# A change to a kernel

A Trainium2 kernel in Tile. Each change is traced through the code before it is run; then its result is given, and at the end why.

## The inputs

The reference program's inputs, by name, type and shape:

~~~text
L0_attn_hidden_states: float32 [2, 1024, 256]
L0_attn_Wqkv_w: float32 [4096, 256]
L0_attn_Wqkv_b: float32 [4096]
L0_attn_lambda_q1: float32 [128]
L0_attn_lambda_k1: float32 [128]
L0_attn_lambda_q2: float32 [128]
L0_attn_lambda_k2: float32 [128]
L0_attn_subln_w: float32 [256]
L0_attn_out_w: float32 [256, 2048]
L0_attn_out_b: float32 [256]
L0_ffn_W1: float32 [1024, 256]
L0_ffn_W2: float32 [256, 1024]
L0_ffn_W3: float32 [1024, 256]
L1_attn_Wq: float32 [256, 256]
L1_attn_bq: float32 [256]
L1_attn_Wk: float32 [256, 256]
L1_attn_bk: float32 [256]
L1_attn_Wv: float32 [256, 256]
L1_attn_bv: float32 [256]
L1_attn_Wo: float32 [256, 256]
L1_attn_bo: float32 [256]
L1_ffn_w12: float32 [8, 256, 256]
L1_ffn_w3: float32 [8, 256, 128]
L1_ffn_router_w: float32 [8, 256]
L1_ffn_expert_bias: float32 [8]
L1_ffn_sw1: float32 [1024, 256]
L1_ffn_sw2: float32 [1024, 256]
L1_ffn_sw3: float32 [256, 1024]
~~~

## The kernel

This version passes the check below. Parts that the changes do not touch are left out, as marked.

~~~python
import math
from collections import deque
from contextlib import ExitStack
from functools import partial
import concourse.bass as bass
import concourse.tile as tile
from concourse import mybir
from concourse.masks import make_identity
from concourse._compat import with_exitstack
F32 = mybir.dt.float32
F32R = mybir.dt.float32r
U32 = mybir.dt.uint32
BF16 = mybir.dt.bfloat16
AF = mybir.ActivationFunctionType
ALU = mybir.AluOpType
AX = mybir.AxisListType
PSUM = bass.MemoryType.PSUM
P = 128
B, S, D = 2, 1024, 256
NT = B * S
NCH = NT // P
NB = NT // 512
CB = S // P
EPS = 1e-5
NEG = -1.0e30
G = 4
HD = 128
LAMBDA_INIT = 0.8 - 0.6 * math.exp(-0.3 * 1)
QSCALE = HD ** -0.5
FF = 1024
NF = FF // P
NH, DH = 16, 16
NTL = 2
RD = 4 * DH
RS = 126
RM = RS + 2
HQ = 4
E = 8
NS = 2 * NT // P + E - 1
def spread(main, *others):
    n = len(main)
    done = [0] * len(others)
    for i, step in enumerate(main):
        step()
        for j, o in enumerate(others):
            want = (i + 1) * len(o) // n
            while done[j] < want:
                o[done[j]]()
                done[j] += 1
@with_exitstack
def block_kernel(ctx: ExitStack, tc: tile.TileContext, t: dict, out: bass.AP):
    nc = tc.nc
    const = ctx.enter_context(tc.tile_pool(name="const", bufs=1))
    xpool = ctx.enter_context(tc.tile_pool(name="xpool", bufs=1))
    xtp = ctx.enter_context(tc.tile_pool(name="xtp", bufs=4))
    small = ctx.enter_context(tc.tile_pool(name="small", bufs=4))
    wf = ctx.enter_context(tc.tile_pool(name="wf", bufs=1))
    psum = {}
    def banks(stack, name, wide, tags):
        pool = stack.enter_context(tc.tile_pool(name=name, bufs=1, space=PSUM))
        psum.update(pool=pool, wide=wide, bank=(8 - 2 * wide) // len(tags))
        psum.update(tags=tags, next=0)
    def ps_wide(name):
        return psum["pool"].tile([P, 2, 512], F32, tag="s", name=name, bufs=psum["wide"])
    def ps_bank(name, tag=None):
        if tag is None:
            tag = psum["tags"][psum["next"] % len(psum["tags"])]
            psum["next"] += 1
        return psum["pool"].tile([P, 512], F32, tag=tag, name=name, bufs=psum["bank"])
    xs = [xpool.tile([P, D], F32, tag=f"x{c}", name=f"x{c}") for c in range(NCH)]
    def load_x(chunks):
        for c in chunks:
            nc.sync.dma_start(out=xs[c], in_=t["x"][c * P : (c + 1) * P, :])
    load_x(range(4))
    ctx.enter_context(tc.manual_schedule(engines={mybir.EngineType.PE}))
    ident = const.tile([P, P], F32, tag="ident", name="ident")
    make_identity(nc, ident)
    mask_qk = const.tile([P, P], F32, tag="mask_qk", name="mask_qk")
# ... lines 79 to 83 left out
    mask_kq = const.tile([P, P], F32, tag="mask_kq", name="mask_kq")
# ... lines 85 to 89 left out
    neg_half = const.tile([P, 2], F32, tag="neg_half", name="neg_half")
    nc.gpsimd.memset(neg_half, -0.5)
    def load(pool, shape, src, name, tag=None, bufs=None):
        w = pool.tile(shape, F32, tag=tag or name, name=name, bufs=bufs)
        nc.sync.dma_start(out=w, in_=src)
        return w
    def rsqrt(dst, src, scale, n):
        nc.gpsimd.tensor_scalar(dst, src, scale, EPS, ALU.mult, ALU.add)
        nc.gpsimd.tensor_tensor(dst, dst, neg_half[:, :n], ALU.pow)
    def layernorm(xc, dst=None):
        st = small.tile([P, 6], F32, tag="ln_st", name="ln_st")
        nc.vector.bn_stats(st, xc)
        mv = small.tile([P, 2], F32, tag="ln_mv", name="ln_mv")
        nc.vector.bn_aggr(mv, st)
        rs = small.tile([P, 1], F32, tag="ln_rs", name="ln_rs")
        rsqrt(rs, mv[:, 1:2], 1.0, 1)
        nc.vector.tensor_scalar(
            xc if dst is None else dst, xc, mv[:, 0:1], rs, ALU.subtract, ALU.mult
        )
    def transposed(blk):
        xt = xtp.tile([P, 2, 512], F32, tag="xt", name=f"xt{blk}")
        pt = ps_wide("pxt")
        for kc in range(2):
# ... lines 113 to 121 left out
    def project(dst, w, cols, xt):
        for kc in range(2):
            nc.tensor.matmul(
                dst, lhsT=w[:, kc, cols], rhs=xt[:, kc, :], start=kc == 0, stop=kc == 1
            )
    l0 = ExitStack()
    banks(l0, "ps0", 2, ["po", "m"])
    wgp = l0.enter_context(tc.tile_pool(name="wgp", bufs=2))
    l0c = l0.enter_context(tc.tile_pool(name="l0c", bufs=1))
    qkv = l0.enter_context(tc.tile_pool(name="qkv", bufs=2))
    wk = l0.enter_context(tc.tile_pool(name="wk", bufs=2))
    def load_group(g, queue=nc.sync):
        wg = wgp.tile([P, 2, 1024], F32, tag="wg", name=f"wg{g}")
        queue.dma_start(out=wg, in_=t["wqkv"][g])
        return wg
# ... lines 137 to 148 left out
    bqs = l0c.tile([P, 16], F32, tag="bqs", name="bqs")
    nc.vector.tensor_scalar(bqs, bqk[:, :16], QSCALE, None, ALU.mult)
    lprod = l0c.tile([P, 2, HD], F32, tag="lprod", name="lprod")
    nc.vector.tensor_tensor(lprod, lam4[:, 0:2, :], lam4[:, 2:4, :], ALU.mult)
    lsum = l0c.tile([P, 2], F32, tag="lsum", name="lsum")
    nc.vector.tensor_reduce(lsum, lprod, AX.X, ALU.add)
    lexp = l0c.tile([P, 2], F32, tag="lexp", name="lexp")
    nc.scalar.activation(lexp, lsum, AF.Exp)
    neglam = l0c.tile([P, 1], F32, tag="neglam", name="neglam")
# ... lines 158 to 167 left out
    def hadamard_w2():
        raw = qkv.tile([P, NF, D], F32, tag="w", name="w2raw")
        nc.sync.dma_start(out=raw, in_=t["w2"].rearrange("(c p) n -> p c n", p=P))
        tmp = qkv.tile([P, NF, D], F32, tag="w", name="w2tmp")
        dst = wf.tile([P, NF, D], F32, tag="wc", name="w2h")
        def step(f2):
            pw = ps_bank("pw2", "m")
            for i in range(2):
                nc.tensor.matmul(
                    pw[:, i * D : (i + 1) * D], lhsT=had, rhs=raw[:, 2 * f2 + i, :],
                    start=True, stop=True,
                )
            nc.scalar.copy(
                tmp[:, 2 * f2 : 2 * f2 + 2, :].rearrange("p c n -> p (c n)"), pw
            )
            if f2 == NF // 2 - 1:
                butterflies()
        def butterflies():
            src, to = tmp, dst
            for h in (1, 2, 4):
                sv = src.rearrange("p (a two h) n -> p a two (h n)", two=2, h=h)
                tv = to.rearrange("p (a two h) n -> p a two (h n)", two=2, h=h)
                nc.gpsimd.tensor_tensor(tv[:, :, 0], sv[:, :, 0], sv[:, :, 1], ALU.add)
                nc.gpsimd.tensor_tensor(tv[:, :, 1], sv[:, :, 0], sv[:, :, 1], ALU.subtract)
                src, to = to, src
        return dst, [partial(step, f2) for f2 in range(NF // 2)]
    def l0_block(g, b):
        blk = dict(g=g, b=b, q=[[None, None], [None, None]], k=[None, None], v=[None, None])
        def q_step(n, hh, m):
            if m == 0:
                blk["q"][n][hh] = qkv.tile(
                    [P, 2, 512], F32, tag=f"q{n}", name=f"q{g}{b}{n}{hh}", bufs=(4, 2)[n]
                )
            i = 2 * hh + m
            pq = ps_bank("pq", "m")
            project(pq, wgs[g], bass.ts(i, P), xts[2 * b + n])
            nc.scalar.activation(
                blk["q"][n][hh][:, m, :], pq, AF.Identity,
                bias=bqs[:, 4 * g + i : 4 * g + i + 1], scale=QSCALE,
            )
        def k_step(n, m):
            if m == 0:
                blk["k"][n] = qkv.tile([P, 2, 512], F32, tag=f"k{n}", name=f"k{g}{b}{n}", bufs=2 - n)
            pk = ps_bank("pk", "m")
            project(pk, wgs[g], bass.ds(512 + m * P, P), xts[2 * b + n])
            j = 16 + 2 * g + m
            nc.vector.tensor_scalar(
                blk["k"][n][:, m, :], pk, bqk[:, j : j + 1], None, ALU.add
            )
        def v_step(n, half):
            if half == 0:
                blk["v"][n] = qkv.tile([P, 4, D], F32, tag=f"v{n}", name=f"v{g}{b}{n}", bufs=2 - n)
# ... lines 220 to 229 left out
            )
        def half(n):
            return [
                partial(q_step, n, 0, 0), partial(k_step, n, 0), partial(q_step, n, 0, 1),
                partial(k_step, n, 1), partial(v_step, n, 0), partial(q_step, n, 1, 0),
                partial(q_step, n, 1, 1), partial(v_step, n, 1),
            ]
        blk["steps"] = [half(0), half(1)]
        return blk
    def l0_step(blk, qi, hh, pair):
# ... lines 240 to 243 left out
        ssum = small.tile([P, 2], F32, tag="ssum", name="ssum")
        def scores(m):
            sc = ps_wide("sc")
            scf = sc.rearrange("p a n -> p (a n)")
            for k0 in range(0, w, 512):
                k1 = min(k0 + 512, w)
                nc.tensor.matmul(
                    scf[:, k0:k1], lhsT=blk["q"][n][hh][:, m, bass.ts(qi % 4, P)],
                    rhs=blk["k"][k0 // 512][:, m, : k1 - k0], start=True, stop=True,
                )
            nc.vector.tensor_tensor(
                scf[:, w - P : w], scf[:, w - P : w], mask_qk, ALU.add
            )
            nm = small.tile([P, 1], F32, tag="nm", name="nm")
            nc.vector.tensor_reduce(nm, scf[:, :w], AX.X, ALU.max, negate=True)
            e = wk.tile([P, S], F32, tag=f"e{m}", name=f"e{m}", bufs=3 - m)
            nc.scalar.activation(
                e[:, :w], scf[:, :w], AF.Exp, bias=nm, accum_out=ssum[:, m : m + 1]
            )
            hold["e"].append(e)
            if m == 1:
                es = hold["e"]
                rr = small.tile([P, 2], F32, tag="rr", name="rr")
                nc.vector.reciprocal(rr, ssum)
                cf = small.tile([P, 1], F32, tag="cf", name="cf")
                nc.vector.tensor_scalar(
                    cf, ssum[:, 0:1], neglam, rr[:, 1:2], ALU.mult, ALU.mult
                )
                nc.vector.tensor_copy(pair["r1"][:, hh : hh + 1], rr[:, 0:1])
                nc.vector.scalar_tensor_tensor(
                    es[0][:, :w], es[1][:, :w], cf, es[0][:, :w], ALU.mult, ALU.add
                )
        def turn(half):
# ... lines 277 to 280 left out
            if half == 0:
                hold["pT"] = wk.tile([P, S], F32, tag="pT", name="pT")
# ... lines 283 to 291 left out
        def values():
            if hh == 0:
                pair["po"] = ps_bank("po", "po")
            po = pair["po"]
            for kc in range(qi + 1):
                nc.tensor.matmul(
                    po[:, hh * D : (hh + 1) * D], lhsT=hold["pT"][:, bass.ts(kc, P)],
                    rhs=blk["v"][kc // 4][:, kc % 4, :], start=kc == 0, stop=kc == qi,
                )
            if hh == 1:
                norm()
        def norm():
            po, r1 = pair["po"], pair["r1"]
            ss = small.tile([P, 2], F32, tag="ss", name="ss")
            sq = wk.tile([P, D], F32, tag="sq", name="sq", bufs=1)
# ... lines 307 to 311 left out
            rs = small.tile([P, 2], F32, tag="rs", name="rs")
            rsqrt(rs, ss, 1.0 / D, 2)
            nc.gpsimd.tensor_tensor(rs, rs, r1, ALU.mult)
            on = pair["on"] = wk.tile([P, 4, P], F32, tag="on", name="on")
# ... lines 316 to 321 left out
    def l0_out(blk, qi, pair):
        g, c = blk["g"], blk["b"] * CB + qi
        def turn():
            pt = ps_bank("pot", "m")
            for i in range(4):
                nc.tensor.transpose(pt[:, bass.ts(i, P)], pair["on"][:, i, :], ident)
            oT = pair["oT"] = wk.tile([P, 4, P], F32, tag="oT", name="oT")
            nc.scalar.copy(oT.rearrange("p c n -> p (c n)"), pt)
        def product():
            py = ps_bank("py", "m")
            for i in range(4):
                nc.tensor.matmul(
                    py[:, :D], lhsT=pair["oT"][:, i, :], rhs=outw[:, 4 * g + i, :],
                    start=i == 0, stop=i == 3,
                )
            nc.vector.tensor_tensor(xs[c], xs[c], py[:, :D], ALU.add)
            if g == G - 1:
                layernorm(xs[c])
        return turn, product
    def gated(sgs, hT, wa, cols_a, wb, cols_b, xt):
        def step(f):
            pg = ps_wide("pg")
            project(pg[:, 0, :], wa, cols_a(f), xt)
            project(pg[:, 1, :], wb, cols_b(f), xt)
            sg = sgs()
            nc.scalar.activation(sg, pg[:, 0, :], AF.Sigmoid)
            nc.vector.tensor_tensor(sg, sg, pg[:, 0, :], ALU.mult)
            nc.vector.tensor_tensor(hT(f), sg, pg[:, 1, :], ALU.mult)
        return [partial(step, f) for f in range(NF)]
    def f0_down(blk, hT):
        def step(c):
            po = ps_bank("pd")
            for f in range(NF):
                nc.tensor.matmul(
                    po[:, :D], lhsT=hT(f)[:, bass.ts(c, P)], rhs=w2h[:, f, :],
                    start=f == 0, stop=f == NF - 1,
                )
            xc = xs[4 * blk + c]
            nc.vector.tensor_tensor(xc, xc, po[:, :D], ALU.add)
            layernorm(xc)
        return [partial(step, c) for c in range(4)]
    blocks = [l0_block(g, b) for g in range(G) for b in range(B)]
    def turn_x(blk):
        xts[blk] = transposed(blk)
        for c in range(4 * blk, 4 * blk + 4):
            nc.gpsimd.tensor_tensor(xs[c], xs[c], outb, ALU.add)
    turn_x(0)
    for step in blocks[0]["steps"][0]:
        step()
    turn_x(1)
    fill = deque()
    for i, blk in enumerate(blocks):
        fill.extend(blk["steps"][1])
        if i + 1 < len(blocks):
            fill.extend(blocks[i + 1]["steps"][0])
    flow = deque()
    outs = deque()
    def l0_round(scores, beside):
        none = lambda *a: None, lambda: None, None
        turn, values, ended = flow.popleft() if len(flow) == 2 or not scores else none
        product = None
        turn(0)
        if scores:
            scores(0)
        turn(1)
        if outs and outs[0] is None:
            outs.popleft()
            pair_turn, product = outs.popleft()
            pair_turn()
        elif outs:
            outs.appendleft(None)
        if beside:
            beside.popleft()()
        if scores:
            scores(1)
# ... lines 397 to 399 left out
        if ended:
            outs.append(ended)
    for i, blk in enumerate(blocks):
        g, b = blk["g"], blk["b"]
        if b == 0 and g + 1 < G:
            wgs.append(load_group(g + 1))
        if i == 0:
            w2h, hadamard = hadamard_w2()
        for qi in range(CB):
            if i == 0 and qi == 3:
                turn_x(2)
            if i == 0 and qi == 6:
                turn_x(3)
            pair = {"r1": small.tile([P, 2], F32, tag="r1", name="r1", bufs=6)}
            for hh in range(2):
                scores, turn, values = l0_step(blk, qi, hh, pair)
                if i == 1 and hadamard:
                    hadamard.pop(0)()
                l0_round(scores, fill)
                flow.append((turn, values, l0_out(blk, qi, pair) if hh else None))
    xt = transposed(0)
    h0 = [qkv.tile([P, NF // 2, 512], F32, tag="w", name=f"h0{i}") for i in range(2)]
    f0 = deque(
        gated(
            lambda: wk.tile([P, S], F32, tag="e1", name="sg")[:, :512],
            lambda f: h0[f // 4][:, f % 4, :], w1, lambda f: bass.ts(f, P),
            w3, lambda f: bass.ts(f, P), xt,
        )
    )
    while flow:
        l0_round(None, f0)
    flow.extend([(lambda half: None, lambda: None, None)] * 4)
    while outs:
        l0_round(None, f0)
    while f0:
        f0.popleft()()
    for step in f0_down(0, lambda f: h0[f // 4][:, f % 4, :]):
        step()
    l0.close()
    wl = ctx.enter_context(tc.tile_pool(name="wl", bufs=1))
# ... lines 440 to 451 left out
    big = ctx.enter_context(tc.tile_pool(name="big", bufs=1))
    def hidden(i):
        return big.tile([P, NF, 512], F32, tag=f"big{i % 3}", name="hidden")
    banks(ctx, "ps1", 3, ["po", "m"])
    rt = ctx.enter_context(tc.tile_pool(name="rt", bufs=1))
    chosen = rt.tile([P, 2, NCH, E], F32, tag="chosen", name="chosen")
    used = rt.tile([P, NCH, E], F32, tag="used", name="used")
    share = rt.tile([P, 2, NCH], F32, tag="share", name="share")
    slot = rt.tile([P, 2, NCH], U32, tag="slot", name="slot")
    wrow = rt.tile([P, NS], U32, tag="wrow", name="wrow")
    ones = rt.tile([P, P], F32, tag="ones", name="ones")
    nc.gpsimd.memset(ones, 1.0)
    earlier = rt.tile([P, P], F32, tag="earlier", name="earlier")
    nc.gpsimd.affine_select(
        out=earlier, in_=ones, compare_op=ALU.is_ge, fill=0.0, base=-1,
        pattern=[[1, P]], channel_multiplier=-1,
    )
    steps = rt.tile([P, NS], F32, tag="steps", name="steps")
    nc.gpsimd.iota(
        steps, pattern=[[P, NS]], base=0, channel_multiplier=0,
        allow_small_or_imprecise_dtypes=True,
    )
    lane = rt.tile([P, 1], F32, tag="lane", name="lane")
    nc.gpsimd.iota(
        lane, pattern=[[0, 1]], base=0, channel_multiplier=1,
        allow_small_or_imprecise_dtypes=True,
    )
    mid = ExitStack()
    l1c = mid.enter_context(tc.tile_pool(name="l1c", bufs=1))
    w1p = mid.enter_context(tc.tile_pool(name="w1p", bufs=2))
    identb = l1c.tile([P, P], BF16, tag="identb", name="identb")
    nc.vector.tensor_copy(identb, ident)
    maskb = l1c.tile([P, 2, P], BF16, tag="maskb", name="maskb")
    nc.vector.tensor_copy(maskb[:, 0, :], mask_qk)
    nc.vector.tensor_copy(maskb[:, 1, :], mask_kq)
    va = l1c.tile([P, CB, NH, 32], F32, tag="va", name="va")
    nc.gpsimd.memset(va, 0.0)
    nc.gpsimd.memset(va[:, :, :, DH : DH + 1], 1.0)
    al = l1c.tile([P, S], F32, tag="al", name="al")
    nc.gpsimd.iota(
        al, pattern=[[1, S]], base=-(S - 1), channel_multiplier=0,
        allow_small_or_imprecise_dtypes=True,
    )
    nc.gpsimd.tensor_scalar(al, al, slope, None, ALU.mult)
    alh = w1p.tile([P, S], F32R, tag="pe", name="alh", bufs=5)
    nc.scalar.activation(alh, al, AF.Identity, scale=sgn[:, 0:1])
    nc.gpsimd.tensor_scalar(al, al, sgn[:, 1:2], None, ALU.mult)
    nc.gpsimd.tensor_tensor(al.bitcast(F32R), al, alh.bitcast(F32), ALU.add)
    xg = tc.dram_tile([NS * P, D], F32, name="xg")
    yg = tc.dram_tile([NS * P, D], F32, name="yg")
    zero = l1c.tile([P, D], F32, tag="zero", name="zero")
    nc.gpsimd.memset(zero, 0.0)
    cleared = [
        nc.sync.dma_start(out=xg[j * P : (j + 1) * P, :], in_=zero) for j in range(NS)
    ]
    def temp(name):
        return w1p.tile([P, 2, 512], F32, tag="pe", name=name, bufs=5)
    def half_temp():
        return temp("sg")[:, 0, :]
    def f0_gated(blk, to):
        xt = transposed(blk)
        hT = hidden(blk - 1)
        to.append(lambda f: hT[:, f, :])
        return gated(
            half_temp, to[-1],
            w1, lambda f: bass.ts(f, P), w3, lambda f: bass.ts(f, P), xt,
        )
    def l1_begin(b, xt2):
        def turn(n):
            xt2.append(transposed(2 * b + n))
            for c in range(4 * n, 4 * n + 4):
                nc.gpsimd.tensor_tensor(xs[b * CB + c], xs[b * CB + c], bo1, ALU.add)
        return [partial(turn, n) for n in range(2)]
    NQ = NH // HQ
    def l1_values(xt2):
        def step(n):
            pv = ps_wide("pv1").rearrange("p a (b n) -> p (a b) n", b=2)
            for c in range(4):
                for kc in range(2):
                    nc.tensor.matmul(
                        pv[:, c, :], lhsT=xt2[n][:, kc, bass.ts(c, P)],
                        rhs=wv[:, kc, :], start=kc == 0, stop=kc == 1,
                    )
            for c in range(4):
                nc.vector.tensor_tensor(
                    va[:, 4 * n + c, :, :DH],
                    pv[:, c, :].rearrange("p (h e) -> p h e", e=DH),
                    bv1.rearrange("p (h e) -> p h e", e=DH),
                    ALU.add,
                )
        return [partial(step, n) for n in range(2)]
    def l1_project(tl, xt2, qk):
        def side(i, n):
            w, bias = ((wq, bq1), (wkk, bk1))[i]
            if n == 0:
                qk.append(w1p.tile([P, 2, S], F32R, tag=f"hl{i}", name=f"hl{i}", bufs=1))
            hi, lo = (qk[i][:, e, n * 512 : (n + 1) * 512] for e in range(2))
            pq = ps_bank("pq1", "m")
            project(pq, w, bass.ts(tl, P), xt2[n])
            nc.scalar.activation(hi, pq, AF.Identity, bias=bias[:, tl : tl + 1])
            nc.vector.scalar_tensor_tensor(
                lo, pq, bias[:, tl : tl + 1], hi.bitcast(F32), ALU.add, ALU.subtract
            )
        return [partial(side, i, n) for i in range(2) for n in range(2)]
    parts = [None] * 4
    def l1_parts(i):
        pool = big if i else l1c
        parts[i] = pool.tile([P, 2, 2, S], F32R, tag=f"big{i - 1}", name=f"qk{i}")
        for e in range(2):
            for r, v in ((RD, 1.0 - e), (RD + 32, 1.0 * e)):
                nc.gpsimd.memset(parts[i][r : r + 32, e, :, :].bitcast(F32), v)
    def l1_stack(u, qk):
        def head(h):
            n = HQ * (u % NQ) + h
            r = slice(DH * (n % 8), DH * (n % 8) + DH)
            j = h % 2
            to_ = parts[2 * (u % 2) + h // 2]
            q, k = (a.bitcast(F32) for a in qk)
            for i, to, rows, src in (
                (0, 0, 32, q[r, 0:1].to_broadcast([DH, 2, S])),
                (0, 32, 32, q[r, 1:2].to_broadcast([DH, 2, S])),
                (1, 0, 32, k[r]), (1, 32, 32, k[r]),
                (1, RD, 2, al[2 * n : 2 * n + 2]),
            ):
                nc.sync.dma_start(
                    out=to_[to : to + rows, i, j, :].bitcast(F32), in_=src
                )
        return [partial(head, h) for h in range(HQ)]
    def l1_maxima(u):
        mx = small.tile([P, CB, HQ], F32, tag="mx", name="mx", bufs=2)
        mp = small.tile([P, 2, HQ, 2, 4], F32, tag="mp", name="mp", bufs=2)
        def chunk(qi, k0, p, halves):
            w = (qi + 1) * P
            k1 = min(k0 + 512, w)
            sc = ps_wide("sm")
            st = parts[2 * (u % 2) + p]
            for j in range(2):
                nc.tensor.matmul(
                    sc[:, j, : k1 - k0], lhsT=st[:RS, 0, j, bass.ts(qi, P)],
                    rhs=st[:RS, 1, j, k0:k1], start=True, stop=k1 < w,
                )
                if k1 == w:
                    nc.tensor.matmul(
                        sc[:, j, k1 - k0 - P : k1 - k0], lhsT=identb, rhs=maskb[:, 0, :],
                        start=False, stop=True,
                    )
            to = mx[:, qi, 2 * p : 2 * p + 2]
            if w > 512:
                to = small.tile([P, 2], F32, tag=f"mx{k0}", name="mxp")
                halves.append(to)
            nc.vector.tensor_reduce(
                to.unsqueeze(2), sc[:, :, : k1 - k0], AX.X, ALU.max, negate=True
            )
            if len(halves) == 2:
                nc.vector.tensor_tensor(
                    mx[:, qi, 2 * p : 2 * p + 2], halves[0], halves[1], ALU.min
                )
        def split(half):
            m = mx[:, 4 * half : 4 * half + 4, :].rearrange("p i h -> p h i")
            hi, lo = mp[:, half, :, 0, :], mp[:, half, :, 1, :]
            nc.vector.tensor_copy(hi.bitcast(F32R), m)
            nc.vector.tensor_tensor(lo, m, hi, ALU.subtract)
        def turn(half):
            pm = ps_bank("pm", "m")
            nc.tensor.transpose(
                pm[:32, :P], mp[:, half].rearrange("p h e i -> p (h e i)"), ident
            )
            mT = w1p.tile([32, P], F32, tag="mT", name="mT")
            nc.scalar.copy(mT, pm[:32, :P])
            for h in range(HQ):
                nc.sync.dma_start(
                    out=parts[2 * (u % 2) + h // 2][
                        RS:RM, 0, h % 2, half * 512 : (half + 1) * 512
                    ].bitcast(F32),
                    in_=mT[8 * h : 8 * h + 8, :],
                )
        out = []
        for half in (1, 0):
            steps = []
            for qi in range(4 * half, 4 * half + 4):
                halves = [], []
                for k0 in reversed(range(0, (qi + 1) * P, 512)):
                    steps += [partial(chunk, qi, k0, p, halves[p]) for p in range(2)]
            out += [steps, partial(split, half), partial(turn, half)]
        return out
    def l1_attend(u):
        hold = {}
        def scores(qb, kc, p, pes):
            q0 = max(kc * P, qb * 512)
            w = (qb + 1) * 512 - q0
            sc = ps_wide("sk")
            st = parts[2 * (u % 2) + p]
            for j in range(2):
                nc.tensor.matmul(
                    sc[:, j, :w], lhsT=st[:RM, 1, j, bass.ts(kc, P)],
                    rhs=st[:RM, 0, j, q0 : q0 + w], start=True, stop=kc < 4 * qb,
                )
                if kc >= 4 * qb:
                    nc.tensor.matmul(
                        sc[:, j, :P], lhsT=identb, rhs=maskb[:, 1, :], start=False, stop=True
                    )
            pe = temp("pe")
            nc.scalar.activation(pe[:, :, :w], sc[:, :, :w], AF.Exp, scale=DH ** -0.5)
            pes.append((w, pe))
        def values(qb, kc, pes):
            if kc == 0:
                hold["po"] = ps_bank("po1", "po")
            for h in range(HQ):
                w, pe = pes[h // 2]
                nc.tensor.matmul(
                    hold["po"][32 * h : 32 * h + 32, 512 - w :],
                    lhsT=va[:, kc, HQ * (u % NQ) + h, :], rhs=pe[:, h % 2, :w],
                    start=kc == 0, stop=kc == 4 * qb + 3,
                )
            if kc == 4 * qb + 3:
                if qb == 1:
                    hold["oT"] = w1p.tile([P, 2, 512], F32, tag="oT1", name="oT1", bufs=1)
                nc.scalar.copy(hold["oT"][:, qb, :], hold["po"])
                extra.append(partial(out, qb))
        def out(qb):
            pt = ps_bank("pt1", "m")
            for i in range(4):
                nc.tensor.transpose(
                    pt[:, bass.ts(i, P)], hold["oT"][:, qb, bass.ts(i, P)], ident
                )
            pv = pt.rearrange("p (a e) -> p a e", e=32)
            rd = small.tile([P, 16, 1], F32, tag="rd", name="rd")
            nc.vector.reciprocal(rd, pv[:, :, DH : DH + 1])
            c0 = HQ * (u % NQ) * DH
            for i in range(4):
                nc.vector.tensor_tensor(
                    osb[:, 4 * qb + i, c0 : c0 + 64].rearrange("p (j e) -> p j e", e=DH),
                    pv[:, 4 * i : 4 * i + 4, :DH],
                    rd[:, 4 * i : 4 * i + 4, :].to_broadcast([P, 4, DH]),
                    ALU.mult,
                )
        groups = []
        for qb in (1, 0):
            for kc in range(4 * qb + 4):
                pes = []
                groups.append(
                    (partial(scores, qb, kc, 0, pes), partial(scores, qb, kc, 1, pes),
                     partial(values, qb, kc, pes))
                )
        return groups
    def l1_out(b):
        hold = {}
        def turn(n):
            pt = ps_wide("pto").rearrange("p a n -> p (a n)")
            for i in range(4):
                for kc in range(2):
                    nc.tensor.transpose(
                        pt[:, (2 * i + kc) * P : (2 * i + kc + 1) * P],
                        osb[:, 4 * n + i, bass.ts(kc, P)], ident,
                    )
            to = temp("aT").rearrange("p a n -> p (a n)")
            hold["aT"] = to.rearrange("p (i c n) -> p i c n", i=4, c=2)
            nc.scalar.copy(to[:, :512], pt[:, :512])
            nc.vector.tensor_copy(to[:, 512:], pt[:, 512:])
        def product(n):
            py = ps_wide("py1").rearrange("p a (b n) -> p (a b) n", b=2)
            for i in range(4):
                for kc in range(2):
                    nc.tensor.matmul(
                        py[:, i, :], lhsT=hold["aT"][:, i, kc, :], rhs=wo[:, kc, :],
                        start=kc == 0, stop=kc == 1,
                    )
            for i in range(4):
                xc = xs[b * CB + 4 * n + i]
                nc.vector.tensor_tensor(xc, xc, py[:, i, :], ALU.add)
                layernorm(xc)
        return [partial(f, n) for n in (1, 0) for f in (turn, product)]
    NU = B * NQ
    xt2 = [[], []]
    qk = [[] for _ in range(NU // 2)]
    hs = [None]
    for blk in range(1, NB):
        main = f0_gated(blk, hs)
        beside = []
        if blk > 1:
            beside.append(f0_down(blk - 1, hs[blk - 1]))
        if blk > 1:
            l1_parts(blk - 2)
        if blk == 3:
            beside.append(
                l1_begin(0, xt2[0]) + l1_project(0, xt2[0], qk[0])
                + l1_stack(0, qk[0])
            )
        spread(main, *beside)
    sw1 = load(wf, [P, 2, FF], t["sw1"].rearrange("(k p) f -> p k f", p=P), "sw1", tag="wa")
    sw2 = load(wf, [P, 2, FF], t["sw2"].rearrange("(k p) f -> p k f", p=P), "sw2", tag="wb")
    l1_parts(2)
    sm1, split1, turn1, sm0, split0, turn0 = l1_maxima(0)
    spread(
        f0_down(NB - 1, hs[NB - 1]), l1_values(xt2[0]),
        sm1 + [split1] + sm0[:2] + [turn1] + sm0[2:] + [split0],
    )
    l1_parts(3)
    osb = wf.tile([P, CB, D], F32, tag="wc", name="osb")
    extra = deque([turn0])
    late = None
    rank = const.tile([P, 4, E], F32, tag="rank", name="rank")
    nc.gpsimd.iota(
        rank, pattern=[[0, 4], [-1, E]], base=E, channel_multiplier=0,
        allow_small_or_imprecise_dtypes=True,
    )
    def route(blk, xt):
        def tl(name, n=E):
            return small.tile([P, 4, n], F32, tag="rt_" + name, name="rt_" + name, bufs=2)
        def wide(a):
            return a.to_broadcast([P, 4, E])
        pr = ps_bank("pr", "m")
        prv = pr[:, : 4 * E].rearrange("p (c e) -> p c e", e=E)
# ... lines 765 to 773 left out
        nc.vector.tensor_tensor(
            sel, sc, be.unsqueeze(1).to_broadcast([P, 4, E]), ALU.add
        )
        picked = []
        for i in range(2):
            mx = tl(f"mx{i}", 1)
            nc.vector.tensor_reduce(mx, sel, AX.X, ALU.max)
            cand = tl(f"cand{i}")
            nc.vector.tensor_tensor(cand, sel, wide(mx), ALU.is_equal)
            nc.vector.tensor_tensor(cand, cand, rank, ALU.mult)
            first = tl(f"first{i}", 1)
# ... lines 785 to 787 left out
            nc.vector.tensor_copy(chosen[:, i, 4 * blk : 4 * blk + 4, :], oh)
            picked.append(oh)
            if i == 0:
                nc.vector.scalar_tensor_tensor(
# ... lines 792 to 808 left out
    def prefix(wp, name, src, n, inner):
        cur = wp.tile([P, n, inner], F32, tag=name + "0", name=name, bufs=1)
        nc.vector.memset(cur[:, 0, :], 0.0)
        nc.vector.tensor_copy(cur[:, 1:, :], src[:, : n - 1, :])
        k = 1
        while k < n:
            nxt = wp.tile([P, n, inner], F32, tag=f"{name}{k}", name=name, bufs=1)
            nc.vector.tensor_copy(nxt[:, :k, :], cur[:, :k, :])
            nc.vector.tensor_tensor(nxt[:, k:, :], cur[:, k:, :], cur[:, : n - k, :], ALU.add)
            cur, k = nxt, 2 * k
        return cur
    def places_of_tokens(wp):
        before = prefix(wp, "cum", used, NCH, E)
        mine = wp.tile([P, E, 1], F32, tag="mine", name="mine", bufs=1)
        nc.vector.tensor_reduce(mine, used.rearrange("p c e -> p e c"), AX.X, ALU.add)
        pp = ps_bank("pp", "m")
        flat = lambda a: a.rearrange("p c e -> p (c e)")
        nc.tensor.matmul(pp[:, :P], lhsT=earlier, rhs=flat(used), start=True, stop=False)
        nc.tensor.matmul(pp[:, :P], lhsT=ones, rhs=flat(before), start=False, stop=True)
        nc.tensor.matmul(pp[:, P : P + E], lhsT=ones, rhs=flat(mine), start=True, stop=True)
        more = wp.tile([P, E, NCH], F32, tag="more", name="more", bufs=1)
        nc.vector.tensor_tensor(
            more, pp[:, P : P + E].unsqueeze(2).to_broadcast([P, E, NCH]),
            steps[:, :NCH].unsqueeze(1).to_broadcast([P, E, NCH]), ALU.is_gt,
        )
        tiles = wp.tile([P, E, 1], F32, tag="tiles", name="tiles", bufs=1)
        nc.vector.tensor_reduce(tiles, more, AX.X, ALU.add)
        first = prefix(wp, "first", tiles, E, 1)
        end = wp.tile([P, E, 1], F32, tag="end", name="end", bufs=1)
# ... lines 838 to 840 left out
        place = wp.tile([P, NCH, E], F32, tag="place", name="place", bufs=1)
        nc.vector.tensor_tensor(
            place, pp[:, :P].rearrange("p (c e) -> p c e", e=E),
            flat(first).unsqueeze(1).to_broadcast([P, NCH, E]), ALU.add,
        )
        for i in range(2):
            at = wp.tile([P, NCH, E], F32, tag=f"at{i}", name=f"at{i}", bufs=1)
            nc.vector.tensor_tensor(at, chosen[:, i], place, ALU.mult)
            sum_ = wp.tile([P, NCH, 1], F32, tag=f"sum{i}", name=f"sum{i}", bufs=1)
            nc.vector.tensor_reduce(sum_, at, AX.X, ALU.add)
            nc.vector.tensor_copy(slot[:, i, :], sum_.rearrange("p c o -> p (c o)"))
        past = wp.tile([P, NS, E], F32, tag="past", name="past", bufs=1)
        nc.vector.tensor_tensor(
            past, flat(end).unsqueeze(1).to_broadcast([P, NS, E]),
            steps.unsqueeze(2).to_broadcast([P, NS, E]), ALU.is_le,
        )
        who = wp.tile([P, NS, 1], F32, tag="who", name="who", bufs=1)
        nc.vector.tensor_reduce(who, past, AX.X, ALU.add)
        nc.vector.tensor_scalar(who, who, float(E - 1), float(P), ALU.min, ALU.mult)
        nc.vector.tensor_scalar(who, who, lane, None, ALU.add)
        nc.vector.tensor_copy(wrow, who.rearrange("p c o -> p (c o)"))
    f1 = [{} for _ in range(NB)]
    def f1_turn(blk):
        f1[blk]["xt"] = transposed(blk)
    def f1_route(blk):
        route(blk, f1[blk]["xt"])
    def f1_shared(sgs, blk):
        hS = hidden(blk)
        f1[blk]["s"] = hS
        return gated(
            sgs, lambda f: hS[:, f, :], sw1, lambda f: bass.ts(f, P), sw2,
            lambda f: bass.ts(f, P), f1[blk]["xt"],
        )
    for u in range(NU):
        b, up = divmod(u, NQ)
        groups = l1_attend(u)
        places = [[] for _ in groups]
        behind = [[] for _ in groups]
        maxima = deque()
        if u + 1 < NU:
            heads = l1_stack(u + 1, qk[(u + 1) // 2])
            places[0] += heads[:2]
            places[1] += heads[2:]
            sm1, split1, turn1, sm0, split0, turn0 = l1_maxima(u + 1)
            maxima.extend(sm1 + sm0)
            behind[9] += [split1, partial(extra.appendleft, turn1)]
            behind[11] += [split0, partial(extra.appendleft, turn0)]
        else:
            shared = f1_shared(half_temp, 0)
            for i in range(6):
                places[2 * (i // 2) + 1].append(shared[i])
        if u == NU - 2:
            for blk in range(2):
                places[2 * blk].append(partial(f1_turn, blk))
                places[2 * blk + 1].append(partial(f1_route, blk))
        if u % 2 == 0 and u + 2 < NU:
            t2 = (u + 2) // 2
            b2 = t2 // NTL
            if not xt2[b2]:
                begin = l1_begin(b2, xt2[b2])
                places[0] += begin[:1]
                places[1] += begin[1:]
            for i, step in enumerate(l1_project(t2 % NTL, xt2[b2], qk[t2])):
                behind[3 + i].append(step)
        if up == 0 and b:
            behind[0] += l1_values(xt2[b])
            behind[2].append(lambda b=b: extra.extend(l1_out(b - 1)))
        for i, (sa, sb, av) in enumerate(groups):
            some = deque(maxima.popleft() for _ in range(3 * (i > 3 and bool(maxima))))
            sa()
            if some:
                some.popleft()()
            sb()
            if late is not None:
                late()
            if some:
                some.popleft()()
            for step in places[i]:
                step()
            if extra:
                extra.popleft()()
            if some:
                some.popleft()()
            late = av
            for step in behind[i]:
                step()
    late()
    shared[6]()
    extra.popleft()()
    shared[7]()
    while extra:
        extra.popleft()()
    turn1, product1, turn0, product0 = l1_out(B - 1)
    turn1()
    shared = f1_shared(half_temp, 1)
    for i, then in enumerate(
        (
            [product1], [turn0], [product0], [], [partial(f1_turn, 3)],
            [partial(f1_route, 3), partial(f1_turn, 2)], [partial(f1_route, 2)], [],
        )
    ):
        shared[i]()
        for step in then:
            step()
        if i == 1:
            sw3 = load(
# ... lines 947 to 949 left out
    wp = ctx.enter_context(tc.tile_pool(name="f1p", bufs=3))
    acc = [wp.tile([P, D], F32, tag=f"acc{c}", name=f"acc{c}", bufs=1) for c in range(NCH)]
    def f1_down(c):
        hS = f1[c // 4]["s"]
        po = ps_bank("pd1")
        for f in range(NF):
            nc.tensor.matmul(
                po[:, :D], lhsT=hS[:, f, bass.ts(c % 4, P)], rhs=sw3[:, f, :],
                start=f == 0, stop=f == NF - 1,
            )
        nc.vector.tensor_tensor(acc[c], xs[c], po[:, :D], ALU.add)
    def wait_for(inst, others):
        for o in others:
            tc.add_manual_dep(
                inst.ins, o.ins.name,
                mybir.DependencyInfo(mybir.DependencyClass.Sync, mybir.DependencyReason.DATA),
                reason="rows of the tiles",
            )
    sent = []
    def send():
        for c in range(NCH):
            for i in range(2):
                d = nc.gpsimd.indirect_dma_start(
                    out=xg[:, :],
                    out_offset=bass.IndirectOffsetOnAxis(ap=slot[:, i, c : c + 1], axis=0),
                    in_=xs[c], in_offset=None,
                )
                for o in sent:
                    tc.declare_no_dep(d.ins, o.ins, reason="other rows")
                wait_for(d, cleared)
                sent.append(d)
    def f1_expert(j):
        hold = {}
        def fetch():
            hold["w"] = wp.tile([P, 3 * D], F32, tag="we", name="we", bufs=6)
            nc.gpsimd.indirect_dma_start(
                out=hold["w"], out_offset=None, in_=t["we"],
                in_offset=bass.IndirectOffsetOnAxis(ap=wrow[:, j : j + 1], axis=0),
            )
            hold["x"] = wp.tile([P, D], F32, tag="xj", name="xj", bufs=6)
            d = nc.sync.dma_start(out=hold["x"], in_=xg[j * P : (j + 1) * P, :])
            wait_for(d, sent)
        def turn():
            pt = ps_wide("pxj")[:, 0, :]
            for kc in range(2):
                nc.tensor.transpose(pt[:, bass.ts(kc, P)], hold["x"][:, bass.ts(kc, P)], ident)
            hold["xT"] = wp.tile([P, D], F32, tag="xjT", name="xjT")
            nc.scalar.copy(hold["xT"], pt[:, :D])
        def hidden():
            ph = ps_wide("ph")
            for kc in range(2):
                nc.tensor.matmul(
                    ph[:, 0, :D], lhsT=hold["xT"][:, bass.ts(kc, P)],
                    rhs=hold["w"][:, kc * D : (kc + 1) * D], start=kc == 0, stop=kc == 1,
                )
            h = wp.tile([P, P], F32, tag="hj", name="hj")
            nc.scalar.activation(h, ph[:, 0, :P], AF.Sigmoid)
            nc.vector.tensor_tensor(h, h, ph[:, 0, :P], ALU.mult)
            nc.vector.tensor_tensor(h, h, ph[:, 0, P:D], ALU.mult)
            hold["h"] = h
        def turn_hidden():
            pt = ps_bank("phj", "m")
            nc.tensor.transpose(pt[:, :P], hold["h"], ident)
            hold["hT"] = wp.tile([P, P], F32, tag="hjT", name="hjT")
            nc.vector.tensor_copy(hold["hT"], pt[:, :P])
        def product():
            py = ps_bank("pyj", "po")
            nc.tensor.matmul(
                py[:, :D], lhsT=hold["hT"], rhs=hold["w"][:, 2 * D :], start=True, stop=True
            )
            y = wp.tile([P, D], F32, tag="yj", name="yj")
            nc.scalar.copy(y, py[:, :D])
            nc.sync.dma_start(out=yg[j * P : (j + 1) * P, :], in_=y)
        return fetch, turn, hidden, turn_hidden, product
    ys = [[] for _ in range(NCH)]
    def f1_gather(c):
        for i in range(2):
            g = wp.tile([P, D], F32, tag="yt", name="yt", bufs=12)
            nc.gpsimd.indirect_dma_start(
                out=g, out_offset=None, in_=yg[:, :],
                in_offset=bass.IndirectOffsetOnAxis(ap=slot[:, i, c : c + 1], axis=0),
            )
            ys[c].append(g)
    eps = const.tile([P, 1], F32, tag="eps", name="eps")
    nc.gpsimd.memset(eps, EPS)
    def f1_join(c):
        hold = {}
        def first():
            for i in range(2):
                nc.vector.scalar_tensor_tensor(
                    acc[c], ys[c][i], share[:, i, c : c + 1], acc[c], ALU.mult, ALU.add
                )
            st = small.tile([P, 6], F32, tag="ln_st", name="ln_st")
            nc.vector.bn_stats(st, acc[c])
            mv = hold["mv"] = small.tile([P, 2], F32, tag="ln_mv", name="ln_mv")
            nc.vector.bn_aggr(mv, st)
            rs = hold["rs"] = small.tile([P, 1], F32, tag="ln_rs", name="ln_rs")
            nc.scalar.activation(rs, mv[:, 1:2], AF.Sqrt, bias=eps)
        def second():
            mv, rs = hold["mv"], hold["rs"]
            nc.vector.reciprocal(rs, rs)
            y = wp.tile([P, D], F32, tag="y", name="y")
            nc.vector.tensor_scalar(y, acc[c], mv[:, 0:1], rs, ALU.subtract, ALU.mult)
            nc.sync.dma_start(out=out[c * P : (c + 1) * P, :], in_=y)
        return first, second
    f1_down(0)
# ... lines 1056 to 1062 left out
    sgs = lambda: wp.tile([P, 512], F32, tag="sg", name="sg")
    for step in f1_shared(sgs, 2):
        step()
    shared = f1_shared(sgs, 3)
    for step in shared[:4]:
        step()
    def tile_step(j):
        if j + 4 < NS:
            experts[j + 4][0]()
        for k in range(4):
            if 0 <= j - k < NS:
                experts[j - k][k + 1]()
    spread([partial(tile_step, j) for j in range(NS + 3)], shared[4:])
    order = [4, 5, 6, 7, 0, 8, 9, 10, 1, 11, 12, 13, 2, 14, 15, 3]
    AHEAD = 5
# ... lines 1078 to 1081 left out
    with tc.manual_schedule(engines=engines):
        for c in order[:AHEAD]:
            f1_gather(c)
        for i in range(NCH + 2):
            if i < NCH and order[i] >= 4:
                f1_down(order[i])
            if 1 <= i < NCH + 1:
# ... lines 1089 to 1093 left out
def _arrays(i):
# ... lines 1095 to 1097 left out
    w = a["L0_attn_Wqkv_w"]
    groups = []
    for g in range(G):
        rows = np.concatenate(
            [
                w[g * 512 : (g + 1) * 512],
# ... lines 1104 to 1106 left out
        )
        groups.append(rows.T.reshape(2, P, 1024).transpose(1, 0, 2))
    bias = a["L0_attn_Wqkv_b"]
    had = np.ones((1, 1), f)
# ... lines 1111 to 1115 left out
    slope = np.zeros((P, 1), f)
    slope[: 2 * NH, 0] = np.repeat(slopes, 2) * f(DH**0.5)
    low = np.arange(P) % 2 == 1
    sgn = np.stack([np.where(low, -1.0, 1.0), low], axis=1).astype(f)
# ... lines 1120 to 1127 left out
    d = {
        "x": a["L0_attn_hidden_states"].reshape(NT, D),
        "wqkv": np.stack(groups),
        "bqk": bias[:3072].reshape(24, P).T,
        "bv": bias[3072:],
        "lam": np.stack(
            [a["L0_attn_lambda_" + n] for n in ("q1", "q2", "k1", "k2")]
        ),
        "outw": a["L0_attn_out_w"].T,
# ... lines 1137 to 1160 left out
def kernel(**inputs):
# ... lines 1162 to 1166 left out
    for name, a in _arrays(inputs).items():
        arrays[f"in_{name}_dram"] = a
        args[name] = nc.dram_tensor(
            f"in_{name}_dram", a.shape, mybir.dt.from_np(a.dtype), kind="ExternalInput"
        ).ap()
    out = nc.dram_tensor("out_dram", (NT, D), F32, kind="ExternalOutput").ap()
# ... lines 1173 to 1177 left out
~~~

## The check

Each version is built for the chip and then run in the instruction-level simulator with its race detector on. The run must end, and the outputs must be finite and agree with the reference within bounds. A version can fail by a data race, a semaphore race, a deadlock, NaN or inf, wrong values, a read of memory that it has not written, or a refusal by the build. The simulator fills memory that was never written with NaN and refuses most reads of bytes that still belong to an earlier tile. Tile gives a tile its slot at its first write; tiles of one tag take their slots in the order in which the code first writes them, while other ready work may be reordered; a deadlock over slots is found when the kernel is built. The race detector takes semaphore waits and drains, with what follows from them, as order. Queue order serves between TensorE's matmuls and transposes, except in the row-tile case below; on another engine it does not order a compute instruction's write after an earlier compute instruction's read, whatever the distance. It also counts as data races, when nothing orders them, two engines on one PSUM bank and 32-partition quadrant, reads included; two matmuls from different row tiles of one tiling mode into one bank and quadrant; and two Pool instructions in which different Q7 cores both read or both write the same 16 partitions, the cores being counted from each operand's start partition. A wait on an engine's compute instruction covers its earlier compute instructions. Most reads of SBUF or PSUM bytes last written under another tensor's name are refused, padding included.

## Change 1, to the kernel above

~~~diff
--- before.py
+++ after.py
@@ -560,23 +560,29 @@
         for e in range(2):
             for r, v in ((RD, 1.0 - e), (RD + 32, 1.0 * e)):
                 nc.gpsimd.memset(parts[i][r : r + 32, e, :, :].bitcast(F32), v)
-    def l1_stack(u, qk):
-        def head(h):
-            n = HQ * (u % NQ) + h
-            r = slice(DH * (n % 8), DH * (n % 8) + DH)
-            j = h % 2
-            to_ = parts[2 * (u % 2) + h // 2]
+    def l1_stack(u, qk, half):
+        c = slice(512 * half, 512 * half + 512)
+        def pair(p):
             q, k = (a.bitcast(F32) for a in qk)
-            for i, to, rows, src in (
-                (0, 0, 32, q[r, 0:1].to_broadcast([DH, 2, S])),
-                (0, 32, 32, q[r, 1:2].to_broadcast([DH, 2, S])),
-                (1, 0, 32, k[r]), (1, 32, 32, k[r]),
-                (1, RD, 2, al[2 * n : 2 * n + 2]),
-            ):
+            to_ = parts[2 * (u % 2) + p].bitcast(F32)
+            rows = []
+            for j in range(2):
+                n = HQ * (u % NQ) + 2 * p + j
+                rows.append(slice(DH * (n % 8), DH * (n % 8) + DH))
+                nc.sync.dma_start(out=to_[:32, 1, j, c], in_=k[rows[j], :, c])
                 nc.sync.dma_start(
-                    out=to_[to : to + rows, i, j, :].bitcast(F32), in_=src
-                )
-        return [partial(head, h) for h in range(HQ)]
+                    out=to_[RD : RD + 2, 1, j, c], in_=al[2 * n : 2 * n + 2, c]
+                )
+            nc.gpsimd.tensor_copy(
+                to_[32:64, 1, :, c].bitcast(F32R), to_[:32, 1, :, c].bitcast(F32R)
+            )
+            for j in range(2):
+                for i in range(2):
+                    nc.sync.dma_start(
+                        out=to_[32 * i : 32 * i + 32, 0, j, c],
+                        in_=q[rows[j], i : i + 1, c].to_broadcast([DH, 2, 512]),
+                    )
+        return [partial(pair, p) for p in range(2)]
     def l1_maxima(u):
         mx = small.tile([P, CB, HQ], F32, tag="mx", name="mx", bufs=2)
         mp = small.tile([P, 2, HQ, 2, 4], F32, tag="mp", name="mp", bufs=2)
@@ -590,14 +596,15 @@
                     sc[:, j, : k1 - k0], lhsT=st[:RS, 0, j, bass.ts(qi, P)],
                     rhs=st[:RS, 1, j, k0:k1], start=True, stop=k1 < w,
                 )
-                if k1 == w:
+            if k1 == w:
+                for j in range(2):
                     nc.tensor.matmul(
                         sc[:, j, k1 - k0 - P : k1 - k0], lhsT=identb, rhs=maskb[:, 0, :],
                         start=False, stop=True,
                     )
             to = mx[:, qi, 2 * p : 2 * p + 2]
             if w > 512:
-                to = small.tile([P, 2], F32, tag=f"mx{k0}", name="mxp")
+                to = small.tile([P, 2], F32, tag=f"mx{k0}", name="mxp", bufs=10)
                 halves.append(to)
             nc.vector.tensor_reduce(
                 to.unsqueeze(2), sc[:, :, : k1 - k0], AX.X, ALU.max, negate=True
@@ -625,15 +632,15 @@
                     ].bitcast(F32),
                     in_=mT[8 * h : 8 * h + 8, :],
                 )
-        out = []
-        for half in (1, 0):
-            steps = []
-            for qi in range(4 * half, 4 * half + 4):
-                halves = [], []
-                for k0 in reversed(range(0, (qi + 1) * P, 512)):
-                    steps += [partial(chunk, qi, k0, p, halves[p]) for p in range(2)]
-            out += [steps, partial(split, half), partial(turn, half)]
-        return out
+        two = {(qi, p): [] for qi in range(CB) for p in range(2)}
+        pieces = [
+            [
+                [partial(chunk, qi, k0, p, two[qi, p]) for qi in range(q0, q0 + 4)]
+                for p in range(2)
+            ]
+            for q0, k0 in ((4, 512), (4, 0), (0, 0))
+        ]
+        return pieces, split, turn
     def l1_attend(u):
         hold = {}
         def scores(qb, kc, p, pes):
@@ -646,7 +653,8 @@
                     sc[:, j, :w], lhsT=st[:RM, 1, j, bass.ts(kc, P)],
                     rhs=st[:RM, 0, j, q0 : q0 + w], start=True, stop=kc < 4 * qb,
                 )
-                if kc >= 4 * qb:
+            if kc >= 4 * qb:
+                for j in range(2):
                     nc.tensor.matmul(
                         sc[:, j, :P], lhsT=identb, rhs=maskb[:, 1, :], start=False, stop=True
                     )
@@ -735,20 +743,22 @@
         if blk == 3:
             beside.append(
                 l1_begin(0, xt2[0]) + l1_project(0, xt2[0], qk[0])
-                + l1_stack(0, qk[0])
+                + [f for pair in zip(*(l1_stack(0, qk[0], n) for n in (1, 0))) for f in pair]
             )
         spread(main, *beside)
     sw1 = load(wf, [P, 2, FF], t["sw1"].rearrange("(k p) f -> p k f", p=P), "sw1", tag="wa")
     sw2 = load(wf, [P, 2, FF], t["sw2"].rearrange("(k p) f -> p k f", p=P), "sw2", tag="wb")
     l1_parts(2)
-    sm1, split1, turn1, sm0, split0, turn0 = l1_maxima(0)
+    pieces, split, turn = l1_maxima(0)
+    (a0, a1), (b0, b1), (c0, c1) = pieces
     spread(
         f0_down(NB - 1, hs[NB - 1]), l1_values(xt2[0]),
-        sm1 + [split1] + sm0[:2] + [turn1] + sm0[2:] + [split0],
+        a0 + b0 + c0 + a1 + b1 + [partial(split, 1)] + c1[:2] + [partial(turn, 1)]
+        + c1[2:] + [partial(split, 0)],
     )
     l1_parts(3)
     osb = wf.tile([P, CB, D], F32, tag="wc", name="osb")
-    extra = deque([turn0])
+    extra = deque([partial(turn, 0)])
     late = None
     rank = const.tile([P, 4, E], F32, tag="rank", name="rank")
     nc.gpsimd.iota(
@@ -878,13 +888,27 @@
         behind = [[] for _ in groups]
         maxima = deque()
         if u + 1 < NU:
-            heads = l1_stack(u + 1, qk[(u + 1) // 2])
-            places[0] += heads[:2]
-            places[1] += heads[2:]
-            sm1, split1, turn1, sm0, split0, turn0 = l1_maxima(u + 1)
-            maxima.extend(sm1 + sm0)
-            behind[9] += [split1, partial(extra.appendleft, turn1)]
-            behind[11] += [split0, partial(extra.appendleft, turn0)]
+            pieces, split, turn = l1_maxima(u + 1)
+            if u == 0:
+                pieces = [pieces[i][p] for p in range(2) for i in range(2)] + pieces[2]
+                counts = [0] * 4 + [3] * 8
+            else:
+                pieces = [two for pair in pieces for two in pair]
+                counts = [2] * len(groups)
+            for some in pieces:
+                maxima.extend(some)
+            later = l1_stack(u + 1, qk[(u + 1) // 2], 1)
+            for step, pair in enumerate(l1_stack(u + 1, qk[(u + 1) // 2], 0)):
+                places[step] += [later[step]] * (u == 0) + [pair]
+            for step, half in ((9 if u == 0 else 7, 1), (11, 0)):
+                behind[step] += [
+                    partial(split, half), partial(extra.appendleft, partial(turn, half))
+                ]
+            if u + 2 < NU:
+                for step in range(2):
+                    places[8 + step].append(
+                        lambda u=u, p=step: l1_stack(u + 2, qk[(u + 2) // 2], 1)[p]()
+                    )
         else:
             shared = f1_shared(half_temp, 0)
             for i in range(6):
@@ -901,12 +925,12 @@
                 places[0] += begin[:1]
                 places[1] += begin[1:]
             for i, step in enumerate(l1_project(t2 % NTL, xt2[b2], qk[t2])):
-                behind[3 + i].append(step)
+                behind[3 + i + (u == 0)].append(step)
         if up == 0 and b:
             behind[0] += l1_values(xt2[b])
             behind[2].append(lambda b=b: extra.extend(l1_out(b - 1)))
         for i, (sa, sb, av) in enumerate(groups):
-            some = deque(maxima.popleft() for _ in range(3 * (i > 3 and bool(maxima))))
+            some = deque(maxima.popleft() for _ in range(min(counts[i], len(maxima))))
             sa()
             if some:
                 some.popleft()()
~~~

### Trace

1. Hunks in order.
 - `l1_stack(u, qk, half)`: column slice `c`; two `pair` steps; k rows 0..31 and `al` rows 64..65 by DMA; k rows 32..63 by a new Pool `tensor_copy`; q rows by DMA. Buffers `parts[...]`, `hl0`, `hl1`, `al`.
 - `chunk`: mask matmuls moved after both `j` matmuls; tags `mx0`/`mx512` get `bufs=10`.
 - `l1_maxima`: returns `pieces, split, turn`, with order by `k0` and `p`.
 - `scores`: the same mask move.
 - Block 3: stack called for halves 1 and 0. Spread list for unit 0 reordered; `extra` takes `partial(turn, 0)`.
 - Unit loop: `counts`, earlier half-1 stack for unit u+2, `split` after group 7 or 9, projections one group later at u=0.

2. Does the new stack hold the old bytes? Old: `(1, 0, 32, k[r])` put a [16,2,1024] source into 32 rows, row 2d+e. New: `k[rows[j], :, c]` is [16,2,512] into `to_[:32, 1, j, c]`, the same row order for 512 columns. Rows 32..63 were the same `k[r]`; now they are copied from rows 0..31. q: i=0 puts hi in rows 0..31, i=1 puts lo in rows 32..63, as before. `al` goes to rows 64..65. The halves cover 0:512 and 512:1024. Values agree.

3. Is the Pool copy legal and ordered? Input starts at partition 0, output at 32, 32 partitions, free [2,512], both SBUF, both `F32R`. Its source was stored by producers with F32R outputs (`hi`, `lo`), so another rounding to F32R changes nothing. Both `j` DMAs into rows 0..31 precede the copy in the code, so no byte is read unwritten, and Tile makes the copy wait on them. The tile is the same `parts[i]`, so the name matches.

4. Can different Q7 cores clash on the copy? Counted from each start, cores 0 and 1 read rows 0..31 and write rows 32..63. Other Pool writers of `parts` are the memsets at rows 64 and 96, other partitions. The next copy into the same bytes has the same starts, hence the same cores. The Trainium skill's warning is about a Pool instruction reading what another core wrote just before; this copy's input comes from DMA, and its output is read by TensorE through a semaphore. A later occupant of the `big` tags, `hidden`, is written by VectorE in `gated`. No clash among these.

5. Do the moved mask matmuls damage accumulation? `sc` is [P,2,512] F32: `j=0` and `j=1` are separate 2 KiB banks. The order is now start j0, start j1, mask j0, mask j1. The skill page on PSUM says `first_mm` clears bits of one bank and the quadrants written, so j1's start leaves j0's bits set and each mask adds. Chunk (qi=4, k0=512): w=640, k1=640, start with stop false, mask at columns 0:128. Chunk (4,0): k1=512<640, stop true, no mask. Chunk (0,0): k1=128=w, masked. `scores` is alike. K is 126 or 128, one full row tile. Closed.

6. Are the chunk lists complete? `((4,512),(4,0),(0,0))`, two p, four qi: 24 chunks. `two[qi,p]` gets the 512 entry before the 0 entry; at two entries the `ALU.min` writes `mx`. For qi<4, w≤512 writes `mx` directly.
 Unit 0: a0, b0, c0, a1, b1 precede split(1); c0 and all c1 precede split(0).
 u=0: counts 0 for groups 0..3, then 3: 24. Order a0 b0 a1 b1 c0 c1; chunk 15 falls in group 9, and split(1) is in `behind[9]`. Group 11 ends chunk 23 before split(0).
 u≥1: 2 per group; (4,0) p1 ends in group 7, split(1) in `behind[7]`. Chunks 22 and 23 are in group 11, split(0) behind it. With two entries the third `if some` is empty.
 At u=7 `maxima` is empty, so `min` gives 0.

7. Can the `mx512` slots deadlock? For u≥1 eight tiles (p0 and p1) are live before the first (4,0) chunk frees one. Ten slots suffice; the former pool default of four would not. `mx0` is consumed at once. Growth is twelve tiny tiles, and a space total cannot be formed with lines left out.

8. Are stacked columns ready when read? At u≥1 group 0 runs chunks with k0=512 for unit u+1 before `places[0]`. They read columns 512 and up of both operands, stacked as half 1 in groups 8 and 9 of unit u-1. For u=1 that is `l1_stack(2, qk[1], 1)` at u=0. For u=0 `places[0]` and `places[1]` carry `later` and half 0, ahead of group 4. Half 0 for u≥1 lands in groups 0 and 1, and is first read in group 4 (k0=0). Last: u=6 stacks half 0 of unit 7; its half 1 came at u=5 (5+2=7<8). Ready throughout.

9. Does the early half-1 write spoil the current unit? At group 8 of u it targets `parts[2 * (u % 2) + p]`, still in use. Groups 0..7 are qb=1; groups 8..11 are qb=0, kc 0..3, reading keys in 0:512 and queries up to q0+w=512. Columns from 512 were last read in group 7, earlier in code, so Tile adds the write-after-read wait. Rows 126..127 are not touched. Closed by `w = (qb + 1) * 512 - q0`.

10. Is `qk` right at that moment, with `hl0`/`hl1` at `bufs=1`? u=0: `l1_project` for qk[1] in `behind[4..7]`, after stack(1) read qk[0] in groups 0 and 1, and before group 8 reads qk[1]. u=2: qk[2] in `behind[3..6]`, after stack(3, half 0) in groups 0 and 1; stack(3, half 1) was in u=1. u=1's stack(3) uses qk[1], still current. The lambda binds `u=u, p=step`, so late binding does no harm.

11. Do the `turn` steps arrive in time? At u≥1 turn(1) is at the left of `extra` after group 7 and runs in group 8, writing rows 126..127 of the other parts; turn(0) runs in group 0 of the next unit, before its qb=0 groups at 8. `out(1)` follows in group 9. One `m` bank with PE in code order: `pm` frees by the scalar copy into `mT`, whose DMAs wait only on finished readers. No cycle seen.

12. Slot reuse at the end: `hidden(0)` at u=7 takes `big0`, parts[1], last used at u=6, and no stack writes it afterwards since u+2<NU fails. `hidden(1)` takes `big1` after the loop. Initial order: `l1_parts(1)` precedes stack(0) in block 3; `l1_parts(3)` precedes u=0. Closed.

13. Weighing: no fault was found in order, values, slots or legality. The riskiest new access is the half-1 write into the current unit's parts; it closes on the qb=0 ranges ending at column 512. The Pool copy is second, closed by Tile's waits. Forecast: it passes, the remaining doubt being in lines left out and the builder's handling of the copy.

Verdict before the run: it passes the check (chance of passing: 86 in 100).

### Result

The version passed the check. It also gave the right result on a Trainium2 chip.

## Why change 1 passed

A near version read memory that it had not written, or went out of bounds:

~~~text
RuntimeError: Attempt to read data for sbuf tensor mx_8695 (id: 1766) accessed memory that's potentially conflicting with
  - mx_7962 (line 587, id: 1684)
~~~

From that version to this one:

~~~diff
--- before.py
+++ after.py
@@ -895,4 +895,5 @@
             else:
                 pieces = [two for pair in pieces for two in pair]
+                counts = [2] * len(groups)
             for some in pieces:
                 maxima.extend(some)
~~~

The easiest place to break was the match between the pace of the maxima chunks and the `split` that reads `mx`. For u≥1 the diff puts `split(1)` in `behind[7]`. It copies `mx[:, 4 * half : 4 * half + 4, :]`, so all eight (qi 4..7, p) entries must already be written. These come from the `ALU.min` after the second piece. In the order of `pieces`, the (4,0) p1 chunks are numbers 12 to 15. `counts = [2] * len(groups)` issues 16 chunks by group 7, so the last one is issued just before the split. At u=0, `[0] * 4 + [3] * 8` with a split behind group 9 gives 18 chunks where 16 are needed.

The near version lacks that line in the else branch, so `counts` keeps the u=0 list. Groups 4 to 7 then issue 12 chunks, and the four (4,0) p1 chunks are missing. `split(1)` reads `mx` columns 2:4 for qi 4..7, which this tile has not written. With `bufs=2` those bytes still belong to an older `mx` tile. The message names two `mx` tiles. It is likely the first such read at u=1, where unit 2's tile takes unit 0's slot. The deciding rule comes from the check: most reads of bytes that still belong to an earlier tile are refused.

The trace in hindsight. The forecast was right. Step 6 decided it: it counted 2 chunks per group for u≥1, found that (4,0) p1 ends in group 7, and placed split(1) behind that group. Step 7's slot count for `mx512` (eight live, ten slots) backs the same order. 

Step 13 ranked the half-1 write as the riskiest access, while the near version broke on the chunk count that step 6 had closed. The pass settles the doubt about the builder accepting the Pool `tensor_copy`; the chip run adds a right result there. The space total in step 7 was left unformed, and the build that passed settles it.

To carry over. When a change reorders queued work and also moves the step that consumes it, count in each unit how many pieces have been issued by that step, and check that a per-branch pacing list is set in every branch instead of surviving from an earlier loop pass.
